# A change to a kernel

A Trainium2 kernel in raw Bass. Each change is traced through the code before it is run; then its result is given, and at the end why.

## The inputs

From the reference program:

~~~python
kernel_name = 'mk_conv_attn_hybrid_d2_conv_nhwc128_8b78d5'
~~~

The reference program's inputs, by name, type and shape:

~~~text
x: float32 [4, 32, 128, 128]
L0_conv_key_w: float32 [1, 16, 16, 9, 2]
L0_conv_key_skip_w: float32 [1, 16]
L0_conv_key_skip_b: float32 [16]
L0_conv_query_w: float32 [1, 16, 16, 9, 2]
L0_conv_query_skip_w: float32 [1, 16]
L0_conv_query_skip_b: float32 [16]
L0_conv_value_w: float32 [1, 16, 16, 9, 2]
L0_conv_value_skip_w: float32 [1, 16]
L0_conv_value_skip_b: float32 [16]
L0_conv_proj_w: float32 [16, 1, 32, 17, 2]
L0_conv_proj_skip_w: float32 [16, 1]
L0_conv_proj_skip_b: float32 [1]
L0_conv_norm1_g: float32 [1]
L0_conv_norm1_b: float32 [1]
L0_conv_attn_norm_g: float32 [1]
L0_conv_attn_norm_b: float32 [1]
L0_conv_norm2_g: float32 [1]
L0_conv_norm2_b: float32 [1]
L0_conv_mixer_w1: float32 [1, 1, 32, 17, 2]
L0_conv_mixer_skip_w1: float32 [1, 1]
L0_conv_mixer_skip_b1: float32 [1]
L0_conv_mixer_norm_g1: float32 [1]
L0_conv_mixer_norm_b1: float32 [1]
L0_conv_mixer_w2: float32 [1, 1, 32, 17, 2]
L0_conv_mixer_skip_w2: float32 [1, 1]
L0_conv_mixer_skip_b2: float32 [1]
L0_conv_mixer_norm_g2: float32 [1]
L0_conv_mixer_norm_b2: float32 [1]
L0_conv_mixer_out_g: float32 [1]
L0_conv_mixer_out_b: float32 [1]
L1_attn_rotation_params: float32 [16384]
L1_attn_entangle_params: float32 [16384]
L1_attn_Wq: float32 [128, 128]
L1_attn_Wk: float32 [128, 128]
L1_attn_Wv: float32 [128, 128]
L1_ffn_router_w: float32 [128, 8]
L1_ffn_router_b: float32 [8]
L1_ffn_expert_w: float32 [8, 128, 128]
L1_ffn_expert_b: float32 [8, 128]
~~~

## The kernel

This version passes the check below. Parts that the changes do not touch are left out, as marked.

~~~python
from contextlib import ExitStack
import numpy as np
import concourse.bass as bass
from concourse import mybir
F32 = mybir.dt.float32
F32R = mybir.dt.float32r
F16 = mybir.dt.float16
ALU = mybir.AluOpType
ACT = mybir.ActivationFunctionType
AX = mybir.AxisListType
P = 128
NB, NT, NH, NW = 4, 32, 128, 128
NI = NB * NT
HEADS = 16
# ... lines 15 to 17 left out
FM = 2 * K17
ROWS = 2 * K17
NM = ROWS * K17
MT = [(m, min(P, NM - m)) for m in range(0, NM, P)]
LOWT = 4
HC = 34
GRP = 4
# ... lines 25 to 29 left out
PIX = NH * NW
# ... lines 31 to 36 left out
EXPERTS = 8
SCALARS = ['L0_conv_norm1_g', 'L0_conv_norm1_b', 'L0_conv_attn_norm_g', 'L0_conv_attn_norm_b',
# ... lines 39 to 42 left out
def tables():
# ... lines 44 to 49 left out
    idft[:K17] = np.cos(2 * np.pi * k * n.T / P)
    idft[K17:FM] = np.sin(2 * np.pi * k * n.T / P)
    twice = np.where(np.arange(P) % K17 > 0, 2.0, 1.0)[:, None]
    batch = np.kron(np.eye(NB), np.ones((NT, NT))) / NT
    low = np.zeros((ROWS, K17))
    low[0:8, 1:9] = 2
# ... lines 56 to 63 stand in the diff
    var[:, 1:, 0, 0] = 0.5
    tie = np.arange(EXPERTS)[None, :] < np.arange(EXPERTS)[:, None]
    axis = np.full(P, P ** -0.5)
    axis[P - 1] -= 1.0
    house = np.eye(P) - 2.0 / (axis @ axis) * np.outer(axis, axis)
    house[:, P - 1] = 0.0
    pick = np.zeros((P, 2))
    pick[P - 1, 0] = 1.0
    def on_all(a):
        return np.broadcast_to(a.reshape(1, -1), (P, a.size))
    three = np.zeros((P, 3, P))
# ... lines 75 to 81 stand in the diff
        where[name] = (at, at + a.shape[1])
        at += a.shape[1]
    return np.concatenate([a for _, a in parts], 1).astype(np.float32), where
class Names(dict):
    def __getattr__(self, name):
        return self[name]
# ... lines 88 to 92 left out
    def step(self, ins):
        ins.then_inc(self.sem, 1)
        self.n += 1
        self.eng.wait_ge(self.sem, self.off + self.n)
    def enter(self, it, per):
        self.before, self.per = self.n, per
# ... lines 99 to 103 left out
def reached(eng, sem, value):
    if not (isinstance(value, int) and value <= 0):
        eng.wait_ge(sem, value)
def over(ap, axis, n):
    shape = list(ap.shape)
    return ap.unsqueeze(axis).to_broadcast(shape[:axis] + [n] + shape[axis:])
def semaphores(nc, held, stage, names):
    made = {n: nc.alloc_semaphore(f"{stage}_{n}") for n in names.split()}
    held.extend(made.values())
    return Names(made)
def memory(nc, ctx, where):
    m = Views()
    def sb(scope, name, shape, dtype=F32):
        return scope.enter_context(nc.sbuf_tensor(name, shape, dtype))
# ... lines 118 to 120 left out
    m.ident = keep[:, 0:P]
    m.tie = keep[:, slice(*where['tie'])].rearrange("p (i j) -> p i j", i=EXPERTS)
    m.house = keep[:, slice(*where['house'])]
    m.pick = keep[:, slice(*where['pick'])]
# ... lines 125 to 128 left out
    m.col = small[:, 144:176]
    m.gram = small[:, 176:208]
    m.pair = [ctx.enter_context(nc.psum_tensor(f"banks_{i}", [P, 1024], F32))[:, :] for i in range(4)]
    m.ps = [m.pair[i // 2][:, i % 2 * 512:i % 2 * 512 + 512] for i in range(8)]
    shared = sb(ctx, "row_stats_and_image_stage", [P, 2 * GRP * NW])
    m.st = shared[:, 0:6 * NI].rearrange("p (t s) -> p t s", s=6)
    with ExitStack() as l0:
# ... lines 136 to 138 left out
        def tab(name, rows=P):
# ... lines 140 to 143 left out
        m.rows, m.cols, m.batch, m.low, m.var = tab('rows', FM), tab('cols', FM), tab('batch'), tab('low'), tab('var')
        pair = sb(l0, "pair", [P, 2, 2 * NM])
        m.wraw = pair[0:64, 0, :].rearrange("p (r k c) -> p r k c", r=ROWS, c=2)
        m.weff = pair[0:64, 1, :].rearrange("p (c m) -> p c m", c=2)
        m.feat = pair[:, 0, :].rearrange("p (x y) -> p x y", x=FM)
# ... lines 149 to 160 left out
        m.modes = sb(l0, "modes", [P, 2, NM])
        r = sb(l0, "transposed", [P, 1920])
        m.turned = r[:, :]
        m.modesT = r[:, 0:1280].rearrange("p (k c t) -> p k c t", k=5, c=2)
        m.wT = r[:, 1280:1920].rearrange("p (k c h) -> p k c h", k=5, c=2)
# ... lines 166 to 180 left out
    m.half33 = b[:, 0:P * FQ].rearrange("p (t x) -> p t x", t=P)
    m.threes = m.coef.rearrange("p x y -> p (x y)")[:, 0:3 * P]
    m.three = m.threes.rearrange("p (j h) -> p j h", j=3)[0:3 * FM]
    m.square = m.a[:, :, :].rearrange("p a b -> p (a b)")[:, 0:FM * FM]
    m.spreadc, m.shift, m.row8 = m.turned[:, 1408:1536], m.turned[:, 1536:1664], m.turned[0:1, 1664:1792]
    m.slots = b[:, 8448:8448 + SLOTS * GRP * NW].rearrange("p (s t w) -> p s t w", s=SLOTS, t=GRP)
# ... lines 187 to 195 stand in the diff
                               for i in range(3))
    m.dcq = b[0:1, 12804:13316].rearrange("p (h s) -> p h s", h=HEADS)
    m.dck = b[0:1, 13316:15364].rearrange("p (h t) -> p h t", h=HEADS)
    m.wk = b[:, 15364:16384]
    m.zprod = [v.rearrange("p (k h t) -> p k h t", k=4, h=4)
# ... lines 201 to 212 left out
        m.wt = sb(l1, "weights", [P, 2, QW])
# ... lines 214 to 235 left out
        m.both = sb(l1, "both_maps", [P, 3 * D])
# ... lines 237 to 251 left out
        m.pb = sb(l2, "scaled", [P, 3, 4, D])
        m.half = sb(l2, "scaled_halves", [P, 2, 2, D])
# ... lines 254 to 266 left out
def stage_tokens(nc, held, m, ins, const):
    s = semaphores(nc, held, "tokens", "dft tables x0 x1 x2 x3 weights cleared scalars v sums averaged added rooted split "
# ... lines 269 to 280 left out
    inside, mean, var, rstd, _ = m.norms
    wide = m.wide
    ready, shift = wide[:, 0:P], wide[:, P:2 * P]
# ... lines 284 to 287 left out
    with nc.Block() as block:
        @block.sync
        def _(sp):
            for g in range(NG):
                if g >= SLOTS:
                    sp.wait_ge(s.first, g - SLOTS + 1)
                sp.dma_start(m.slots[:, g % SLOTS], cols[:, g * GRP:g * GRP + GRP, :]).then_inc(slot[g % SLOTS], 16)
                if g in (3, 6, 9, 12):
                    q = g // 3 - 1
# ... lines 297 to 303 stand in the diff
            pool.tensor_copy(m.rowsH, m.three).then_inc(s.split, 1)
            pool.tensor_copy(m.colsH, m.cols).then_inc(s.split, 1)
            pool.wait_ge(s.split, 2)
            pool.tensor_tensor(m.rowsL, m.three, m.rowsH, ALU.subtract).then_inc(s.split, 1)
            pool.tensor_tensor(m.colsL, m.cols, m.colsH, ALU.subtract).then_inc(s.split, 1)
            pool.wait_ge(s.split, 4)
        @block.scalar
        def _(act):
            def scalar(i):
                src = ins[SCALARS[i]]
                if len(src.shape) == 2:
                    src = src.rearrange("a b -> (a b)")
                act.dma_start(m.sc[:, i:i + 1], src.partition_broadcast(P)).then_inc(s.scalars, 16)
            def conv(i):
# ... lines 318 to 320 left out
                if n == 'proj':
                    w = ins['L0_conv_proj_w'][:, 0]
                    act.dma_start(m.wraw[48:64, 0:16], w[:, 0:16]).then_inc(s.weights, 16)
                    act.dma_start(m.wraw[48:64, K17 + 1:ROWS], w[:, 31:15:-1]).then_inc(s.weights, 16)
# ... lines 325 to 328 left out
                act.dma_start(m.wraw[16 * i:16 * i + 16, 0:8, 0:9], w[:, 0:8]).then_inc(s.weights, 16)
                act.dma_start(m.wraw[16 * i:16 * i + 16, K17 + 1:K17 + 9, 0:9], w[:, 15:7:-1]).then_inc(s.weights, 16)
# ... lines 331 to 334 left out
            act.wait_ge(s.cleared, 1)
            with nc.allow_non_contiguous_dma(reason="skip weights and biases, a few numbers"):
                for g in range(NG):
                    act.wait_ge(s.first, g + 1)
                    act.copy(m.half33[:, g * GRP:g * GRP + GRP, :],
                             m.ps[g % 4][:, 0:GRP * FQ].rearrange("p (t x) -> p t x", t=GRP)).then_inc(s.copied, 1)
# ... lines 341 to 344 left out
                    if g == 28:
                        act.wait_ge(s.added, 1)
                        act.activation(rstd, var, ACT.Sqrt).then_inc(s.rooted, 1)
                    if g == 30:
                        act.wait_ge(s.added, 2)
                        act.activation(m.col[:, 4:5], m.col[:, 3:4], ACT.Sqrt).then_inc(s.rooted, 1)
# ... lines 351 to 359 left out
            act.wait_ge(s.weights, 16 * 8)
            act.wait_ge(s.scalars, 16 * (len(SCALARS) + 7))
        @block.tensor
        def _(pe):
            pe.wait_ge(s.dft, 16)
            for g in range(NG):
# ... lines 366 to 371 left out
                if g == 25:
                    pe.wait_ge(s.tables, 48)
                    pe.wait_ge(s.sums, 1)
                    pe.matmul(m.ps[4][:, 0:32], m.batch, total, start=True, stop=True).then_inc(s.averaged, 1)
                if g == 27:
                    pe.wait_ge(s.sums, 2)
                    pe.matmul(m.ps[5][:, 0:32], m.batch, var, start=True, stop=True).then_inc(s.averaged, 1)
            pe.wait_ge(s.spread, 1)
            pe.matmul(m.ps[6][:, 0:NB], ready, m.ident[:, 0:P:NT], start=True, stop=True)
            pe.matmul(m.ps[6][:, NB:2 * NB], shift, m.ident[:, 0:P:NT], start=True, stop=True).then_inc(s.picked, 1)
# ... lines 382 to 393 left out
        def _(vec):
# ... lines 395 to 412 left out
            vec.tensor_scalar(var, m.ps[5][:, 0:32], EPS, None, ALU.add).then_inc(s.added, 1)
# ... lines 414 to 416 left out
            vec.tensor_copy(shift.rearrange("p (g k) -> p g k", k=4), over(mean, 2, 4)).then_inc(s.spread, 1)
# ... lines 418 to 434 left out
            vec.wait_ge(s.copied, NG)
# ... lines 436 to 455 left out
def load_mixer(eng, m, ins, i, sem):
    w = ins[f'L0_conv_mixer_w{i}'][0, 0]
    eng.dma_start(m.mixw[:, 0:16], w[0:16].partition_broadcast(P)).then_inc(sem, 16)
    eng.dma_start(m.mixw[:, K17 + 1:ROWS], w[31:15:-1].partition_broadcast(P)).then_inc(sem, 16)
def form_modes(vec, c, feat, modes, k):
    f = feat.rearrange("p (a x) (b y) -> p a x b y", a=2, b=2)
    cc, cs, sc, ss = (f[:, a, 0:K17, b, 0:K17] for a in (0, 1) for b in (0, 1))
    re, im = (modes[:, i].rearrange("p (r k) -> p r k", r=ROWS) for i in (0, 1))
    vec.tensor_tensor(re[:, 0:K17], cc, ss, ALU.subtract)
    vec.tensor_tensor(re[:, K17:ROWS], cc, ss, ALU.add)
    vec.tensor_tensor(im[:, K17:ROWS], sc, cs, ALU.subtract)
    c.step(vec.scalar_tensor_tensor(out=im[:, 0:K17], in0=sc, scalar=-1.0, in1=cs, op0=ALU.mult, op1=ALU.subtract))
def stage_modes(nc, held, m):
    s = semaphores(nc, held, "modes", "v modes weights high turned copied gram")
    R2 = 2.0 ** 0.5
    wt = m.weff.rearrange("p c (r k) -> p c r k", r=ROWS)
# ... lines 472 to 479 stand in the diff
    with nc.Block() as block:
        @block.vector
        def _(vec):
            c = Chain(vec, s.v)
            wre, wim = wt[:, 0], wt[:, 1]
            vec.tensor_copy(wre, m.wraw[:, :, :, 0])
            c.step(vec.tensor_copy(wim, m.wraw[:, :, :, 1]))
            pr, nr = wre[0:48, 1:9, 0], wre[0:48, K17 + 1:K17 + 9, 0]
            pi, ni = wim[0:48, 1:9, 0], wim[0:48, K17 + 1:K17 + 9, 0]
            even, odd = m.spare[0:48, 0:8], m.spare[0:48, 8:16]
            vec.tensor_tensor(even, pr, nr, ALU.add)
            c.step(vec.tensor_tensor(odd, pi, ni, ALU.subtract))
            vec.tensor_scalar(pr, even, 0.5, None, ALU.mult)
            vec.tensor_scalar(nr, even, 0.5, None, ALU.mult)
# ... lines 494 to 504 stand in the diff
            c.step(vec.tensor_scalar(h[:, :, 0:K33:32], f[:, :, 0:K33:32], by, R2, ALU.mult, ALU.mult))
            c.step(vec.tensor_scalar(h[:, 0, :], f[:, 0, :], by, R2, ALU.mult, ALU.mult))
            c.step(vec.tensor_scalar(h[:, 0, 0:K33:32], f[:, 0, 0:K33:32], by, None, ALU.mult))
            c.step(vec.memset(h[:, 32:66:33, :], 0.0))
            a1, a2, a3, a4 = (m.spare[:, 16 + 32 * i:48 + 32 * i] for i in range(4))
# ... lines 510 to 535 left out
        def _(pe):
            for i, bank in enumerate(banks):
                if i == 0:
                    pe.wait_ge(s.weights, 1)
                if bank[0][4] == 'modes':
                    pe.wait_ge(s.modes, 1)
# ... lines 542 to 544 left out
                mm.then_inc(s.turned, 1)
            pe.wait_ge(s.high, 1)
            for r, cs in enumerate(hbanks):
# ... lines 548 to 551 left out
                mm.then_inc(s.turned, 1)
            for k in range(HC):
                pe.wait_ge(s.copied, len(banks) + k // 4 + 1)
# ... lines 555 to 557 left out
        def _(act):
            for i, bank in enumerate(banks):
                act.wait_ge(s.turned, i + 1)
                for j, (_, n, dst, wide, _) in enumerate(bank):
                    ins = act.copy(dst, m.ps[i % NBK][0:n, j * P:j * P + wide])
                ins.then_inc(s.copied, 1)
            for r, cs in enumerate(hbanks):
                i = len(banks) + r
                act.wait_ge(s.turned, i + 1)
                act.copy(m.gramT[:, cs[0]:cs[-1] + 1, :].rearrange("p c t -> p (c t)"),
                         m.ps[i % NBK][:, 0:P * len(cs)]).then_inc(s.copied, 1)
def stage_weights(nc, held, m):
    s = semaphores(nc, held, "weights", "v")
    w = weight_views(m)
    with nc.Block() as block:
        @block.scalar
        def _(act):
            for g in range(16, 32):
                act.activation(m.a[:, :, g * 4:g * 4 + 4], m.a[:, :, g * 4:g * 4 + 4], ACT.Identity,
                               bias=m.back[:, g:g + 1], scale=m.rstd[:, g:g + 1])
        @block.vector
        def _(vec):
            c = Chain(vec, s.v)
# ... lines 581 to 599 stand in the diff
            vec.tensor_tensor(w.t3, pi, vi, ALU.mult)
            c.step(vec.tensor_tensor(w.t4, pr, pw, ALU.add))
            vec.tensor_tensor(w.t1, w.t1, w.t2, ALU.add)
            c.step(vec.tensor_tensor(w.t4, w.t4, vi, ALU.mult))
            vec.tensor_tensor(w.ur, w.t1, w.t3, ALU.subtract)
            c.step(vec.tensor_tensor(w.t2, pi, vr, ALU.mult))
# ... lines 606 to 610 left out
            c.step(vec.tensor_tensor(w.cg, sk[:, 0:16], sk[:, 16:32], ALU.mult))
            vec.tensor_scalar(w.cg, w.cg, 64.0, None, ALU.mult)
            c.step(vec.tensor_tensor(w.cm, sk[:, 32:48], sk[:, 48:64], ALU.mult))
            aq, ak = w.sum[0:1, 0, 0:16], w.sum[0:1, 0, 16:32]
            bq, bk = m.biases[0:1, 0:16], m.biases[0:1, 16:32]
            c.step(vec.scalar_tensor_tensor(out=w.r1[0:1], in0=aq, scalar=64.0, in1=bk, op0=ALU.mult, op1=ALU.mult))
# ... lines 617 to 623 stand in the diff
    w = Views()
    w.sum = m.wk[:, 0:240].rearrange("p (k h) -> p k h", k=5)
# ... lines 626 to 653 stand in the diff
            c.step(vec.tensor_tensor(m.score, m.ps[0][:, :].rearrange("p (h s) -> p h s", h=HEADS), m.score, ALU.add))
            c.step(vec.tensor_reduce(w.r1, m.score, AX.X, ALU.max))
            vec.tensor_tensor(m.score, m.score, over(w.r1, 2, NT), ALU.subtract).then_inc(s.sub, 1)
            vec.wait_ge(s.exp, 1)
# ... lines 658 to 729 stand in the diff
def stage_mix(nc, held, m, mix):
    s = semaphores(nc, held, "mix", "v mixed added stored xm odd used scaled summed free reduced turned copied low kept")
    w = weight_views(m)
    NCH = PIX // 512
    LOWS = [(0, 512), (512, 1024), (1024, FM * FM)]
# ... lines 735 to 740 stand in the diff
            for i, (lo, hi) in enumerate(LOWS):
                pe.matmul(m.ps[4 + i][:, 0:hi - lo], m.mixA, f0[:, lo:hi], start=True, stop=True).then_inc(s.low, 1)
            def spatial(n):
                reached(pe, s.added, n - 1)
                if n == 0:
                    pe.wait_ge(s.kept, len(LOWS))
# ... lines 747 to 762 stand in the diff
                    pe.wait_ge(s.used, len(steps))
                    pe.wait_ge(s.scaled, len(steps))
                reached(pe, s.copied, k - 2)
                for part in (0, 1):
                    mm = pe.transpose(m.ps[k % 3][:, part * P:part * P + n], m.modesT[0:n, k, part, :], m.ident[0:n, 0:n])
                mm.then_inc(s.turned, 1)
        @block.scalar
        def _(act):
            for i, (lo, hi) in enumerate(LOWS):
                act.wait_ge(s.low, i + 1)
                act.copy(f1[:, lo:hi], m.ps[4 + i][:, 0:hi - lo]).then_inc(s.kept, 1)
            for i, (k, q) in enumerate(steps):
                n = MT[k][1]
# ... lines 776 to 783 stand in the diff
                    act.copy(a[:, j * 512:j * 512 + 512], m.ps[6 + j % 2]).then_inc(s.added, 1)
            for k, (m0, n) in enumerate(MT):
                act.wait_ge(s.turned, k + 1)
                src = m.ps[k % 3][:, 0:2 * P].rearrange("p (c n) -> p c n", c=2)[:, :, 0:n]
                act.copy(m.modes[:, :, m0:m0 + n], src).then_inc(s.copied, 1)
        @block.sync
        def _(sp):
            for q in range(4):
                sp.wait_ge(s.added, NCH // 4 * (q + 1))
                sp.dma_start(mix[:, 32 * q:32 * q + 32, :], m.a[:, 32 * q:32 * q + 32, :]).then_inc(s.stored, 16)
            sp.wait_ge(s.stored, 64)
        @block.vector
        def _(vec):
            def reduce(k):
                n = MT[k][1]
                vec.wait_ge(s.summed, 4 * k + 4)
                for part in (0, 1):
                    e = vec.tensor_reduce(m.modesT[0:n, k, part, :], m.zsum[k % 2][0:n, part], AX.X, ALU.add)
# ... lines 802 to 812 stand in the diff
                if k and q == 1:
                    reduce(k - 1)
            reduce(len(MT) - 1)
            vec.wait_ge(s.reduced, len(MT))
            vec.wait_ge(s.copied, len(MT))
            form_coefficients(vec, m, m.modes[:, 0], m.modes[:, 1])
        @block.gpsimd
        def _(pool):
            for i, (k, q) in enumerate(steps):
                n = MT[k][1]
                pool.wait_ge(s.used, i + 1)
                pool.wait_ge(s.scaled, i + 1)
                if q == 0:
                    reached(pool, s.reduced, k - 1)
                re, im = (m.zsum[k % 2][0:n, part, :, 4 * q:4 * q + 4].rearrange("p t h -> p h t") for part in (0, 1))
                z = m.zprod[i % 4]
                pool.tensor_tensor(re, z[0:n, 0], z[0:n, 1], ALU.subtract)
                pool.tensor_tensor(im, z[0:n, 2], z[0:n, 3], ALU.add).then_inc(s.summed, 1)
def form_coefficients(vec, m, re, im):
    g = m.coef.rearrange("p (a x) (b y) -> p a x b y", a=2, b=2)
    re, im = (v.rearrange("p (r k) -> p r k", r=ROWS) for v in (re, im))
# ... lines 834 to 837 left out
    return vec.scalar_tensor_tensor(out=g[:, 0, :, 1], in0=ip, scalar=-1.0, in1=im_, op0=ALU.mult, op1=ALU.subtract)
# ... lines 839 to 856 left out
def stage_inverse(nc, held, m, kind, mix=None, ins=None):
    s = semaphores(nc, held, "inverse_" + kind, "in0 in1 in2 in3 v sized rooted total scaled turned high low first bhigh "
# ... lines 859 to 870 left out
    def first_mixer(pool):
        scratch = m.ft.rearrange("p x y -> p (x y)")
        zr, zi, t1, t2, wide = (scratch[:, NM * k:NM * k + (NM if k < 4 else 2 * NM)] for k in range(5))
        half = scratch[:, 0:FM * FM].rearrange("p (x y) -> p x y", x=FM)
# ... lines 875 to 880 left out
        pool.memset(m.mixw, 0.0).then_inc(s.cleared, 1)
# ... lines 882 to 888 left out
        re, im = (m.modes[:, i].rearrange("p (r k) -> p r k", r=ROWS) for i in (0, 1))
# ... lines 890 to 894 left out
        pool.wait_ge(s.weights, 32)
# ... lines 896 to 903 left out
        pool.wait_ge(s.turned, len(COEF_BANKS))
# ... lines 905 to 913 left out
    with nc.Block() as block:
        @block.sync
        def _(sp):
            if kind == 'proj':
                mix_img = mix.rearrange("t h w -> h t w")
                for q in range(QUADS):
                    if q >= 4:
                        sp.wait_ge(s.used, 3 * (q - 3))
                    t = slice(12 * q, min(NI, 12 * q + 12))
                    sp.dma_start(m.b[:, t, :], mix_img[:, t, :]).then_inc(arrived[q % 4], 16)
                    if q == 3:
                        sp.wait_ge(s.cleared, 1)
                        load_mixer(sp, m, ins, 1, s.weights)
            if kind == 'mix1':
# ... lines 928 to 934 left out
                sp.wait_ge(s.weights, 32)
        @block.gpsimd
        def _(pool):
            if kind == 'proj':
                first_mixer(pool)
            if kind == 'mix1':
                for b in range(len(sets)):
# ... lines 942 to 946 left out
                    pool.wait_ge(s.ready, b + 1)
# ... lines 948 to 953 left out
        def _(pe):
            def first(q):
# ... lines 956 to 960 left out
                for i, g in enumerate(range(4 * q, min(4 * q + 4, TRIPLES))):
                    n = min(3, NI - 3 * g)
                    part = m.ps[q % 2][0:n * FM, i * NW:i * NW + NW]
# ... lines 964 to 968 left out
            def second(b):
# ... lines 970 to 972 left out
                if b >= 4:
                    pe.wait_ge(s.used, b - 3)
                out = m.ps[2 + b % 4][:, 0:len(gs) * NW]
                part = slice(0, len(gs) * NW)
                pe.matmul(out, m.rowsH[:, j, :], m.halfH[:, q % 2, part], start=True, stop=False)
                pe.matmul(out, m.rowsL[:, j, :], m.halfH[:, q % 2, part], start=False, stop=False)
                pe.matmul(out, m.rowsH[:, j, :], m.halfL[:, q % 2, part], start=False, stop=True).then_inc(s.rows, 1)
            def forward(b):
                pe.wait_ge(s.ready, b + 1)
                if b >= 2:
                    pe.wait_ge(s.copied, b - 1)
# ... lines 984 to 987 left out
            if kind == 'proj':
                pe.wait_ge(s.sized, 1)
                pe.matmul(m.ps[0][:, 0:1], m.unity, m.col[:, 24:25], start=True, stop=True).then_inc(s.total, 1)
            for r, xs in enumerate(COEF_BANKS):
# ... lines 992 to 996 left out
                mm.then_inc(s.turned, 1)
# ... lines 998 to 1010 left out
        def _(act):
            def half(q):
                act.wait_ge(s.first, q + 1)
                if q >= 2:
                    act.wait_ge(s.rows, 3 * (q - 1))
# ... lines 1016 to 1020 left out
            def copied(b):
                act.wait_ge(s.forward, b + 1)
                n = width(b)
                act.copy(images(m.half17, b), m.ps[6 + b % 2][:, 0:n * FM].rearrange("p (t x) -> p t x", t=n))\
                    .then_inc(s.copied, 1)
# ... lines 1026 to 1033 left out
            if kind == 'proj':
                act.wait_ge(s.scaled, 1)
                act.activation(down, m.col[:, 27:28], ACT.Sqrt).then_inc(s.rooted, 1)
                act.wait_ge(s.scaled, 2)
            for r, xs in enumerate(COEF_BANKS):
                act.wait_ge(s.turned, r + 1)
                n = len(xs)
                dst = m.coefH[:, :, xs[0]:xs[0] + n].rearrange("p t x -> p x t")
                src = m.ps[2 + r % 6][0:FM, 0:n * P].rearrange("p (x t) -> p x t", x=n)
# ... lines 1043 to 1068 left out
        def _(vec):
            c = Chain(vec, s.v)
            def half(q):
# ... lines 1072 to 1126 left out
            for r, xs in enumerate(COEF_BANKS):
# ... lines 1128 to 1130 left out
                src = m.ps[2 + r % 6][0:FM, 0:n * P].rearrange("p (x t) -> p x t", x=n)
# ... lines 1132 to 1147 left out
def stage_factors(nc, held, m):
    s = semaphores(nc, held, "factors", "v ones sums summed added rooted row column scale")
    half = m.spare[:, 128:2176]
    ones, total, mean, var = m.spare[:, 0:P], half[:, 0:128], half[:, 128:256], half[:, 256:384]
    root, root2, t = half[:, 384:512], half[:, 512:640], half[:, 640:768]
    dev = half[:, 768:1024].rearrange("p (t k) -> p t k", k=2)
    bi2, prod = half[:, 1024:1152], m.spare[:, 2432:2432 + FM * FM]
# ... lines 1155 to 1229 left out
def stage_mixer(nc, held, m):
    s = semaphores(nc, held, "mixer", "v ones second sums summed added rooted spread rows")
    rounds = [(0, 12), (12, 24), (24, 34)]
    zr, zi, t1, t2 = (m.spare[:, NM * k:NM * k + NM] for k in range(4))
    wide, prod = m.spare[:, 4 * NM:4 * NM + FM * FM], m.spare[:, 0:FM * FM]
    ones = m.unity
    total, mean, t, var = (m.coef.rearrange("p x y -> p (x y)")[:, P * i:P * i + P] for i in range(4))
# ... lines 1237 to 1339 left out
    c.step(vec.scalar_tensor_tensor(out=dev, in0=q, scalar=1.0 / D, in1=dev, op0=ALU.mult, op1=ALU.add))
# ... lines 1341 to 1343 left out
def stage_maps(nc, held, m, ins):
# ... lines 1345 to 1347 left out
    raw, rawT, both, housed, housedT = m.raw, m.rawT, m.both, m.housed, m.housedT
    size, root, fs = m.size, m.root, m.fs
    with nc.Block() as block:
        @block.sync
        def _(sp):
            for i, n in enumerate(names):
                src = ins[n]
                if len(src.shape) == 1:
                    src = src.rearrange("(d e) -> d e", d=D)
# ... lines 1357 to 1387 left out
        def _(vec):
# ... lines 1389 to 1408 left out
            for i in range(3):
                part = housed[:, i * D:i * D + D]
# ... lines 1411 to 1436 left out
QW = 1024
QN = SEQ // QW
# ... lines 1439 to 1469 left out
def stage_attention(nc, held, m):
# ... lines 1471 to 1474 left out
    use = side_uses()
# ... lines 1476 to 1479 left out
        bank, _, freed, n = side(key)
# ... lines 1481 to 1484 left out
        bank, filled, _, n = side(key)
# ... lines 1486 to 1489 left out
    with nc.Block() as block:
        @block.tensor
        def _(pe):
            def scores(t):
# ... lines 1494 to 1502 left out
                part = slice(k * P, k * P + P)
# ... lines 1504 to 1522 left out
            def turn(n, low):
# ... lines 1524 to 1527 left out
                src = m.vL if low else m.vH
# ... lines 1529 to 1546 left out
            def query(c, h):
                pe.wait_ge(s.turned, 4 * c + 4)
                bank = begin(pe, ('query', c, h))
                part = slice(c % QN * QW + 512 * h, c % QN * QW + 512 * h + 512)
# ... lines 1551 to 1554 left out
            def result(c, j):
                pe.wait_ge(s.split, 2 * c + 1 + (j > 0))
                bank = begin(pe, ('result', c, j))
                for i, n in enumerate(tiles(j)):
                    part = slice(n * P, n * P + P)
# ... lines 1560 to 1634 left out
        def _(vec):
            def turned(n, low, i):
# ... lines 1637 to 1666 left out
            def query_low(c, h):
                bank = side(('query', c, h))[0]
                q, part = c % 2, slice(512 * h, 512 * h + 512)
# ... lines 1670 to 1768 left out
        def _(pool):
            done = 0
# ... lines 1771 to 1792 left out
            def split(c, i):
                h, part = i // 2, slice(i // 2 * 512, i // 2 * 512 + 512)
# ... lines 1795 to 1828 left out
BATCHES = [3, 5, 8, 8, 8]
# ... lines 1830 to 1844 left out
def stage_ffn(nc, held, m, ins, out):
# ... lines 1846 to 1860 left out
    with nc.Block() as block:
# ... lines 1862 to 1877 left out
        def _(pe):
# ... lines 1879 to 1884 left out
            def logit(t):
# ... lines 1886 to 1890 left out
                for j in range(GRP):
                    at = ((t - first[k]) * GRP + j) * 2 * EXPERTS
                    part, cols = m.ps[6][:, at:at + 2 * EXPERTS], slice(EXPERTS * D, EXPERTS * D + 2 * EXPERTS)
# ... lines 1894 to 1932 left out
        def _(act):
            def normed(t, tiles):
# ... lines 1935 to 1937 left out
                for j in tiles:
                    img = t * GRP + j
                    e = act.activation(m.ln[:, t % 4, j, 0:D - 1], m.b[:, img, 0:D - 1], ACT.Identity,
                                       scale=m.fac[:, 1, img:img + 1], bias=m.fac[:, 2, img:img + 1])
# ... lines 1942 to 1948 left out
            def exps_of(k):
                act.wait_ge(s.shifted, k + 1)
                part = m.ex[:, 0:BATCHES[k] * GRP, :]
                act.activation(part, part, ACT.Exp).then_inc(s.exp, 1)
            def scaled(n):
# ... lines 1954 to 1957 left out
                for e in range(4):
                    o = act.activation(m.pb[:, n % 3, e, :], m.ps[ABANK[n % 2]][:, e * D:e * D + D], ACT.Copy,
                                       scale=m.gate[:, n, 4 + e:5 + e])
# ... lines 1961 to 2104 left out
def build(nc, ins, const, where, out, upto=99):
    with ExitStack() as ctx:
        mix = nc.dram_tensor("mixed_scratch", (NI, NH, NW), F32, kind="Internal").ap()
        m = memory(nc, ctx, where)
        held = []
# ... lines 2110 to 2136 left out
def kernel(**inputs):
# ... lines 2138 to 2140 left out
    arrays, ins = {}, {}
    for name in NAMES:
        a = np.ascontiguousarray(inputs[name])
        arrays[f"in_{name}"] = a
        ins[name] = nc.dram_tensor(f"in_{name}", a.shape, mybir.dt.from_np(a.dtype), kind="ExternalInput").ap()
# ... lines 2146 to 2152 left out
~~~

## The check

Each version is built for the chip and then run in the instruction-level simulator with its race detector on. The run must end, and the outputs must be finite and agree with the reference within bounds. A version can fail by a data race, a semaphore race, a deadlock, NaN or inf, wrong values, a read of memory that it has not written, or a refusal by the build. The simulator fills memory that was never written with NaN and refuses most reads of bytes that still belong to an earlier tile. The race detector takes semaphore waits and drains, with what follows from them, as order. Queue order serves between TensorE's matmuls and transposes, except in the row-tile case below; on another engine it does not order a compute instruction's write after an earlier compute instruction's read, whatever the distance. It also counts as data races, when nothing orders them, two engines on one PSUM bank and 32-partition quadrant, reads included; two matmuls from different row tiles of one tiling mode into one bank and quadrant; and two Pool instructions in which different Q7 cores both read or both write the same 16 partitions, the cores being counted from each operand's start partition. A wait on an engine's compute instruction covers its earlier compute instructions. Most reads of SBUF or PSUM bytes last written under another tensor's name are refused, padding included.

## Change 1, to the kernel above

~~~diff
--- before.py
+++ after.py
@@ -56,8 +56,11 @@
     low[K17 + 1:K17 + 9, 1:9] = 2
     low[1:9, 0] = 2
     low[0, 0] = 1
-    lowm = np.zeros(P * len(MT))
-    lowm[:NM] = 64 * low.ravel()
+    few = np.zeros((P, 2))
+    for j, (re, im) in enumerate(((1, 0), (0, 1), (1, 0), (0, -1))):
+        for i in range(9):
+            few[9 * j + i] = 64 * low[i, 0] * re, 64 * low[i, 0] * im
+    assert low.sum() == 2 * 136 + 1 and (low[0:8, 1:9] == 2).all() and (low[18:26, 1:9] == 2).all()
     var = np.zeros((2, K17, 2, K17))
     var[:, 1:, :, 1:] = 1
     var[0, 0, :, 1:] = 2
@@ -75,7 +78,7 @@
     for j in range(3):
         three[FM * j:FM * j + FM, j] = idft[:FM]
     parts = [('ident', np.eye(P)), ('tie', on_all(tie)), ('house', house), ('pick', pick), ('dft', dft), ('rows', idft), ('cols', idft * twice),
-             ('batch', batch), ('low', lowm.reshape(len(MT), P).T), ('var', on_all(var)),
+             ('batch', batch), ('low', few), ('var', on_all(var)),
              ('three', three.reshape(P, 3 * P))]
     at, where = 0, {}
     for name, a in parts:
@@ -187,9 +190,19 @@
     m.wide = m.mixw.rearrange("p r k c -> p (r k c)")[:, 0:2 * P]
     m.prod = b[:, 0:8192].rearrange("p (k h t) -> p k h t", k=4, h=HEADS)
     m.hg = b[:, 8448:8448 + FQ * FQ]
-    m.probT = b[:, 8448:10496].rearrange("p (h t) -> p h t", h=HEADS)
-    m.probD = b[:, 0:2048].rearrange("p (h t) -> p h t", h=HEADS)
-    m.mixD = b[:, 2048:2176]
+    m.few = b[:, 8448:10496].rearrange("p (h t) -> p h t", h=HEADS)
+    m.probT = b[:, 8448:9472].rearrange("p (h t) -> p h t", h=HEADS)
+    m.probS = b[:, 9472:9984].rearrange("p (h t) -> p h t", h=HEADS)
+    few = m.feat.rearrange("p x y -> p (x y)")
+    m.fewW = few[0:64, 256:328].rearrange("p (c j i) -> p c j i", c=2, j=4)
+    m.fewX = few[:, 328:400].rearrange("p (s j i) -> p s j i", s=2, j=4)
+    m.wq = few[:, 0:256].rearrange("p (u c h) -> p u c h", u=2, c=2)
+    m.qk = few[:, 400:464].rearrange("p (u h) -> p u h", u=2)
+    m.pq = few[:, 464:592].rearrange("p (i u h) -> p i u h", i=4, u=2)
+    m.aA = few[:, 592:640].rearrange("p (i h) -> p i h", i=3)
+    m.aS = few[:, 640:656]
+    m.lowW = b[0:64, 0:256].rearrange("p (c m) -> p c m", c=2)
+    m.lowX = b[:, 256:512].rearrange("p (c m) -> p c m", c=2)
     m.mixT = b[:, 2176:2304]
     m.mixA = m.turned[:, 1280:1408]
     m.score, m.expo, m.prob = (b[:, 10496 + 512 * i:11008 + 512 * i].rearrange("p (h s) -> p h s", h=HEADS)
@@ -297,7 +310,7 @@
                     sp.dma_start(m.a[:, q * Q:q * Q + Q, :], x[:, q * Q:q * Q + Q, :]).then_inc(arrived[q], 16)
         @block.gpsimd
         def _(pool):
-            pool.memset(m.wraw, 0.0).then_inc(s.cleared, 1)
+            pool.memset(m.feat, 0.0).then_inc(s.cleared, 1)
             pool.memset(m.turned, 0.0)
             pool.memset(m.unity, 1.0)
             pool.wait_ge(s.tables, 48)
@@ -472,8 +485,10 @@
     jobs = []
     for k, (m0, n) in enumerate(MT):
         jobs += [(m.weff[:, cpt, m0:m0 + n], n, m.wT[0:n, k, cpt, :], 64, 'weights') for cpt in (0, 1)]
-    for k, (m0, n) in enumerate(MT):
-        jobs += [(m.modes[:, cpt, m0:m0 + n], n, m.modesT[0:n, k, cpt, :], P, 'modes') for cpt in (0, 1)]
+    jobs += [(m.lowW[:, cpt], P, m.wq[:, 0, cpt, :], 64, 'weights') for cpt in (0, 1)]
+    jobs += [(m.fewW[:, cpt].rearrange("p j i -> p (j i)"), 36, m.wq[0:36, 1, cpt, :], 64, 'weights') for cpt in (0, 1)]
+    jobs += [(m.lowX[:, cpt], P, m.modesT[:, 0, cpt, :], P, 'modes') for cpt in (0, 1)]
+    jobs += [(m.fewX[:, cpt].rearrange("p j i -> p (j i)"), 36, m.modesT[0:36, 1, cpt, :], P, 'modes') for cpt in (0, 1)]
     banks = [jobs[i:i + 2] for i in range(0, len(jobs), 2)]
     hbanks = [list(range(i, min(HC, i + 4))) for i in range(0, HC, 4)]
     NBK = 6
@@ -494,11 +509,27 @@
             vec.tensor_scalar(pi, odd, 0.5, None, ALU.mult)
             vec.tensor_scalar(ni, odd, -0.5, None, ALU.mult)
             c.step(vec.memset(wim[0:48, 0:1, 0], 0.0))
+            for cpt, half in ((0, wre), (1, wim)):
+                vec.tensor_copy(m.fewW[:, cpt], over(half[:, 0:9, 0], 1, 4))
+                pick = m.lowW[:, cpt].rearrange("p (a r k) -> p a r k", a=2, r=8)
+                vec.tensor_copy(pick[:, 0], half[:, 0:8, 1:9])
+                vec.tensor_copy(pick[:, 1], half[:, 18:26, 1:9])
             vec.drain().then_inc(s.weights, 1)
             form_modes(vec, c, m.ft, m.modes, K33)
             flat = m.modes.rearrange("p c m -> p (c m)")
             c.step(vec.tensor_scalar(flat, flat, m.col[:, 0:1], None, ALU.mult))
             c.step(vec.tensor_tensor(m.modes[:, 0, 0:1], m.modes[:, 0, 0:1], m.col[:, 1:2], ALU.add))
+            x0, x1 = (m.modes[:, part].rearrange("p (r k) -> p r k", r=ROWS)[:, 0:9, 0] for part in (0, 1))
+            for part in (0, 1):
+                v = m.modes[:, part].rearrange("p (r k) -> p r k", r=ROWS)
+                pick = m.lowX[:, part].rearrange("p (a r k) -> p a r k", a=2, r=8)
+                vec.tensor_copy(pick[:, 0], v[:, 0:8, 1:9])
+                vec.tensor_copy(pick[:, 1], v[:, 18:26, 1:9])
+            vec.tensor_copy(m.fewX[:, 0, 0], x0)
+            vec.tensor_copy(m.fewX[:, 0, 1:3], over(x1, 1, 2))
+            vec.tensor_copy(m.fewX[:, 0, 3], x0)
+            vec.tensor_copy(m.fewX[:, 1, 0:2], over(x0, 1, 2))
+            vec.tensor_copy(m.fewX[:, 1, 2:4], over(x1, 1, 2))
             vec.drain().then_inc(s.modes, 1)
             h, f, by = m.hg.rearrange("p (x y) -> p x y", x=FQ), m.ft, m.col[:, 0:1]
             c.step(vec.tensor_scalar(m.hg, m.ft.rearrange("p x y -> p (x y)"), by, 2.0, ALU.mult, ALU.mult))
@@ -581,19 +612,23 @@
             sk = m.skips
             n5 = len(MT)
             c.step(vec.tensor_tensor(w.sum, m.wT[:, :, 0, 0:48], over(sk[:, 0:48], 1, n5), ALU.add))
-            qr, kr, vr = w.sum[:, :, 0:16], w.sum[:, :, 16:32], w.sum[:, :, 32:48]
-            qi, ki, vi, pi = (m.wT[:, :, 1, 16 * i:16 * i + 16] for i in range(4))
+            vr = w.sum[:, :, 32:48]
+            vi, pi = (m.wT[:, :, 1, 16 * i:16 * i + 16] for i in (2, 3))
             v0, pr = m.wT[:, :, 0, 32:48], m.wT[:, :, 0, 48:64]
-            low = over(m.low, 2, HEADS)
-            vec.tensor_tensor(w.t1, qr, kr, ALU.mult)
-            vec.tensor_tensor(w.t2, qi, ki, ALU.mult)
-            vec.tensor_tensor(w.t3, qi, kr, ALU.mult)
-            c.step(vec.tensor_tensor(w.t4, qr, ki, ALU.mult))
-            vec.tensor_tensor(w.t1, w.t1, w.t2, ALU.add)
-            c.step(vec.tensor_tensor(w.t3, w.t3, w.t4, ALU.subtract))
-            vec.tensor_tensor(w.ar, w.t1, low, ALU.mult)
-            c.step(vec.tensor_tensor(w.ai, w.t3, low, ALU.mult))
-            c.step(vec.tensor_scalar(w.an, w.ai, -1.0, None, ALU.mult))
+            c.step(vec.tensor_tensor(m.qk, m.wq[:, :, 0, 0:32], over(sk[:, 0:32], 1, 2), ALU.add))
+            q0, k0, q1, k1 = m.qk[:, :, 0:16], m.qk[:, :, 16:32], m.wq[:, :, 1, 0:16], m.wq[:, :, 1, 16:32]
+            vec.tensor_tensor(m.pq[:, 0], q0, k0, ALU.mult)
+            vec.tensor_tensor(m.pq[:, 1], q1, k1, ALU.mult)
+            vec.tensor_tensor(m.pq[:, 2], q1, k0, ALU.mult)
+            c.step(vec.tensor_tensor(m.pq[:, 3], q0, k1, ALU.mult))
+            vec.tensor_tensor(m.pq[:, 0], m.pq[:, 0], m.pq[:, 1], ALU.add)
+            c.step(vec.tensor_tensor(m.pq[:, 2], m.pq[:, 2], m.pq[:, 3], ALU.subtract))
+            vec.tensor_scalar(m.aA[:, 0, :], m.pq[:, 0, 0], 128.0, None, ALU.mult)
+            vec.tensor_scalar(m.aA[:, 1, :], m.pq[:, 2, 0], 128.0, None, ALU.mult)
+            vec.tensor_scalar(m.aA[:, 2, :], m.pq[:, 2, 0], -128.0, None, ALU.mult)
+            c.step(vec.tensor_scalar(m.aS, m.pq[:, 0, 1], m.low[:, 0:1], None, ALU.mult))
+            c.step(vec.scalar_tensor_tensor(out=m.aS, in0=m.pq[:, 2, 1], scalar=m.low[:, 1:2], in1=m.aS,
+                                            op0=ALU.mult, op1=ALU.add))
             pw = over(sk[:, 48:64], 1, n5)
             vec.tensor_tensor(w.t1, v0, pw, ALU.mult)
             vec.tensor_tensor(w.t2, pr, vr, ALU.mult)
@@ -617,7 +652,7 @@
             c.step(vec.scalar_tensor_tensor(out=w.r2[0:1], in0=ak, scalar=64.0, in1=bq, op0=ALU.mult, op1=ALU.mult))
             c.step(vec.scalar_tensor_tensor(out=w.r3[0:1], in0=bq, scalar=64.0, in1=bk, op0=ALU.mult, op1=ALU.mult))
             vec.tensor_copy(m.dcq, over(w.r1[0:1], 2, NT))
-            c.step(vec.tensor_tensor(m.dck, over(m.modesT[0:1, 0, 0, :], 1, HEADS), over(w.r2[0:1], 2, P), ALU.mult))
+            c.step(vec.tensor_tensor(m.dck, over(m.modesT[0:1, 1, 1, :], 1, HEADS), over(w.r2[0:1], 2, P), ALU.mult))
             c.step(vec.tensor_tensor(m.dck, m.dck, over(w.r3[0:1], 2, P), ALU.add))
             c.step(vec.memset(w.one[0:1], 1.0))
 def weight_views(m):
@@ -626,28 +661,24 @@
     big = [m.wk[:, 240 + 80 * i:320 + 80 * i].rearrange("p (k h) -> p k h", k=5) for i in range(9)]
     w.ar, w.ai, w.an, w.ur, w.ui, w.t1, w.t2, w.t3, w.t4 = big
     w.cg, w.cm = m.wk[:, 960:976], m.wk[:, 976:992]
-    w.r1, w.mix = m.wk[:, 640:656], m.wk[:, 656:688]
+    w.r1, w.mix, w.mixT = m.wk[:, 640:656], m.wk[:, 656:688], m.wk[:, 688:720]
     w.r2, w.r3, w.one = m.wk[:, 720:736], m.wk[:, 800:816], m.wk[:, 880:912]
     return w
 def stage_scores(nc, held, m):
-    s = semaphores(nc, held, "scores", "v a p0 p1 p2 p3 used done sub exp cleared probs turned copied mixed mixc")
+    s = semaphores(nc, held, "scores", "v p0 p1 p2 p3 p4 done sub exp cleared mixed mixc")
     w = weight_views(m)
-    ready = [s.p0, s.p1, s.p2, s.p3]
-    left = [(w.ar, 0), (w.ai, 1), (w.ar, 1), (w.an, 0)]
+    ready = [s.p0, s.p1, s.p2, s.p3, s.p4]
+    left = [(0, 0), (1, 1), (0, 1), (2, 0)]
     with nc.Block() as block:
-        def operands(k, j):
-            a, part = left[j]
-            return over(m.modesT[:, k, part, :], 1, HEADS), over(a[:, k, :], 2, P)
+        def operands(j):
+            i, part = left[j]
+            return over(m.modesT[:, 0, part, :], 1, HEADS), over(m.aA[:, i, :], 2, P)
         @block.vector
         def _(vec):
             c = Chain(vec, s.v)
-            for k in range(LOWT):
-                for j in (0, 1):
-                    if k:
-                        vec.wait_ge(s.used, 4 * (k - 1) + j + 1)
-                    x, a = operands(k, j)
-                    vec.tensor_tensor(m.prod[:, j], x, a, ALU.mult).then_inc(ready[j], 1)
-            sh = [HEADS, NT]
+            for j in (0, 1):
+                x, a = operands(j)
+                vec.tensor_tensor(m.prod[:, j], x, a, ALU.mult).then_inc(ready[j], 1)
             gram = over(m.gram, 1, HEADS)
             c.step(vec.tensor_tensor(m.score, gram, over(w.cg, 2, NT), ALU.mult))
             vec.wait_ge(s.done, 1)
@@ -658,72 +689,56 @@
             c.step(vec.tensor_reduce(w.r1, m.expo, AX.X, ALU.add))
             c.step(vec.reciprocal(w.r1, w.r1))
             c.step(vec.tensor_tensor(m.prob, m.expo, over(w.r1, 2, NT), ALU.mult))
+            c.step(vec.transpose(m.probS.rearrange("p h t -> p (h t)"), m.prob.rearrange("p h s -> p (h s)")))
             vec.wait_ge(s.cleared, 2)
             for b in range(NB):
                 q = slice(NT * b, NT * b + NT)
-                ins = vec.tensor_copy(m.probD[q, :, NT * b:NT * b + NT], m.prob[q])
-            ins.then_inc(s.probs, 1)
+                vec.tensor_copy(m.probT[q, :, NT * (b % 2):NT * (b % 2) + NT], m.probS[q])
             c.step(vec.tensor_tensor(m.score, m.prob, over(w.cm, 2, NT), ALU.mult))
             c.step(vec.tensor_reduce(w.mix, m.score.rearrange("p h s -> p s h"), AX.X, ALU.add))
+            c.step(vec.transpose(w.mixT, w.mix))
             for b in range(NB):
                 q = slice(NT * b, NT * b + NT)
-                ins = vec.tensor_copy(m.mixD[q, NT * b:NT * b + NT], w.mix[q])
-            ins.then_inc(s.probs, 1)
-            vec.wait_ge(s.mixed, 1)
-            c.step(vec.tensor_copy(m.mixT, m.ps[5][:, 0:P]))
-            vec.scalar_tensor_tensor(out=m.mixA, in0=m.ps[5][:, 0:P], scalar=m.col[:, 0:1], in1=m.ident,
+                ins = vec.tensor_copy(m.mixT[q, NT * b:NT * b + NT], w.mixT[q])
+            c.step(ins)
+            vec.scalar_tensor_tensor(out=m.mixA, in0=m.mixT, scalar=m.col[:, 0:1], in1=m.ident,
                                      op0=ALU.mult, op1=ALU.add)
             vec.tensor_scalar(m.row8, m.unity[0:1, :], m.col[0:1, 8:9], None, ALU.mult)
             vec.tensor_scalar(m.spreadc, m.unity, m.col[:, 1:2], None, ALU.mult).then_inc(s.mixc, 1)
-            vec.wait_ge(s.mixed, 2)
+            vec.wait_ge(s.mixed, 1)
             c.step(vec.tensor_copy(m.shift, m.ps[6][:, 0:P]))
         @block.gpsimd
         def _(pool):
-            for k in range(LOWT):
-                if k:
-                    pool.wait_ge(s.used, 4 * (k - 1) + 3)
-                x, a = operands(k, 2)
-                pool.tensor_tensor(m.prod[:, 2], x, a, ALU.mult).then_inc(ready[2], 1)
+            x, a = operands(2)
+            pool.tensor_tensor(m.prod[:, 2], x, a, ALU.mult).then_inc(ready[2], 1)
+            pool.tensor_tensor(m.few[0:36], over(m.modesT[0:36, 1, 0, :], 1, HEADS), over(m.aS[0:36], 2, P), ALU.mult)\
+                .then_inc(ready[4], 1)
             pool.wait_ge(s.done, 1)
-            pool.memset(m.probD, 0.0).then_inc(s.cleared, 1)
-            pool.memset(m.mixD, 0.0).then_inc(s.cleared, 1)
+            pool.memset(m.probT, 0.0).then_inc(s.cleared, 1)
+            pool.memset(m.mixT, 0.0).then_inc(s.cleared, 1)
         @block.scalar
         def _(act):
-            for k in range(LOWT):
-                if k:
-                    act.wait_ge(s.used, 4 * (k - 1) + 4)
-                a, part = left[3]
-                for h in range(HEADS):
-                    ins = act.activation(m.prod[:, 3, h, :], m.modesT[:, k, part, :], ACT.Copy, scale=a[:, k, h:h + 1])
-                ins.then_inc(ready[3], 1)
+            for h in range(HEADS):
+                ins = act.activation(m.prod[:, 3, h, :], m.modesT[:, 0, 0, :], ACT.Copy, scale=m.aA[:, 2, h:h + 1])
+            ins.then_inc(ready[3], 1)
+            act.activation(m.col[:, 14:15], m.col[:, 0:1], ACT.Exp)
             act.wait_ge(s.sub, 1)
             act.activation(m.expo, m.score, ACT.Exp).then_inc(s.exp, 1)
-            for i in range(4):
-                act.wait_ge(s.turned, i + 1)
-                act.copy(m.probT[:, 4 * i:4 * i + 4, :].rearrange("p h t -> p (h t)"), m.ps[1 + i][:, :])\
-                    .then_inc(s.copied, 1)
         @block.tensor
         def _(pe):
-            for k in range(LOWT):
-                for j in range(4):
-                    pe.wait_ge(ready[j], k + 1)
-                    for b in range(NB):
-                        q = slice(NT * b, NT * b + NT)
-                        mm = pe.matmul(m.ps[0][q, :], m.modesT[:, k, j // 2, q], m.prod[:, j, :, q],
-                                       start=(k == 0 and j == 0), stop=False)
-                    mm.then_inc(s.used, 1)
+            for i, j in enumerate((0, 2, 3, 1, 4)):
+                pe.wait_ge(ready[j], 1)
+                for b in range(NB):
+                    q = slice(NT * b, NT * b + NT)
+                    if j == 4:
+                        pe.matmul(m.ps[0][q, :], m.modesT[0:36, 1, 1, q], m.few[0:36, :, q], start=False, stop=False)
+                    else:
+                        pe.matmul(m.ps[0][q, :], m.modesT[:, 0, j // 2, q], m.prod[:, j, :, q], start=(i == 0), stop=False)
             for b in range(NB):
                 q = slice(NT * b, NT * b + NT)
-                pe.matmul(m.ps[0][q, :], m.modesT[0:1, 0, 0, q], m.dcq, start=False, stop=False)
+                pe.matmul(m.ps[0][q, :], m.modesT[0:1, 1, 1, q], m.dcq, start=False, stop=False)
                 mm = pe.matmul(m.ps[0][q, :], w.one[0:1], m.dck[:, :, q], start=False, stop=True)
             mm.then_inc(s.done, 1)
-            pe.wait_ge(s.probs, 1)
-            for h in range(HEADS):
-                mm = pe.transpose(m.ps[1 + h // 4][:, (h % 4) * P:(h % 4) * P + P], m.probD[:, h, :], m.ident)
-                if h % 4 == 3:
-                    mm.then_inc(s.turned, 1)
-            pe.wait_ge(s.probs, 2)
-            pe.transpose(m.ps[5][:, 0:P], m.mixD, m.ident).then_inc(s.mixed, 1)
             pe.wait_ge(s.mixc, 1)
             pe.matmul(m.ps[6][:, 0:P], m.spreadc, m.mixT, start=True, stop=False)
             pe.matmul(m.ps[6][:, 0:P], m.unity[0:1, :], m.row8, start=False, stop=True).then_inc(s.mixed, 1)
@@ -735,6 +750,9 @@
     f0, f1 = (v.rearrange("p x y -> p (x y)") for v in (m.feat0, m.feat))
     steps = [(k, q) for k in range(len(MT)) for q in range(4)]
     a = m.a[:, :, :].rearrange("p a b -> p (a b)")
+    def spectral(i, part):
+        v = m.pair[(2 * i + 1 - part) % 3].rearrange("p (a x) -> p a x", a=2)[:, :, 0:256]
+        return v.rearrange("p a (h t) -> p h a t", h=4)
     with nc.Block() as block:
         @block.tensor
         def _(pe):
@@ -747,16 +765,21 @@
                 pe.matmul(m.ps[6 + n % 2], m.mixA, a[:, n * 512:n * 512 + 512], start=True, stop=True).then_inc(s.mixed, 1)
             for i, (k, q) in enumerate(steps):
                 m0, n = MT[k]
-                if i == 2:
+                if i == 1:
                     pe.wait_ge(s.kept, len(LOWS))
-                reached(pe, s.used, i - 2)
-                reached(pe, s.scaled, i - 2)
-                for part in (0, 1):
-                    mm = pe.matmul(m.ps[2 * (i % 3) + part][0:n, :], m.modes[:, part, m0:m0 + n],
-                                   m.probT[:, 4 * q:4 * q + 4, :], start=True, stop=True)
-                mm.then_inc(s.xm, 1)
-                for j in range(2 * i, min(2 * i + 2, NCH)):
-                    spatial(j)
+                for part in (1, 0):
+                    if part:
+                        reached(pe, s.used, i - 1)
+                    else:
+                        reached(pe, s.odd, i)
+                        reached(pe, s.scaled, i)
+                    for half in (0, 1):
+                        rows = slice(64 * half, 64 * half + 64)
+                        mm = pe.matmul(spectral(i, part)[0:n, :, half, :], m.modes[rows, part, m0:m0 + n],
+                                       m.probT[rows, 4 * q:4 * q + 4, :], start=True, stop=True)
+                    mm.then_inc(s.xm, 1)
+                    if 2 * i + 1 - part < NCH:
+                        spatial(2 * i + 1 - part)
             for k, (m0, n) in enumerate(MT):
                 pe.wait_ge(s.reduced, k + 1)
                 if k == 0:
@@ -776,8 +799,8 @@
                 act.wait_ge(s.odd, i + 1)
                 reached(act, s.summed, i - 3)
                 for h in range(4):
-                    o = act.activation(m.zprod[i % 4][0:n, 3, h, :], m.ps[2 * (i % 3) + 1][0:n, h * P:h * P + P], ACT.Copy,
-                                       scale=w.ur[0:n, k, 4 * q + h:4 * q + h + 1])
+                    o = act.activation(m.zprod[i % 4][0:n, 3, h, :].rearrange("p (a t) -> p a t", a=2),
+                                       spectral(i, 1)[0:n, h], ACT.Copy, scale=w.ur[0:n, k, 4 * q + h:4 * q + h + 1])
                 o.then_inc(s.scaled, 1)
                 for j in range(2 * i, min(2 * i + 2, NCH)):
                     act.wait_ge(s.mixed, j + 1)
@@ -802,11 +825,12 @@
                 e.then_inc(s.reduced, 1)
             for i, (k, q) in enumerate(steps):
                 n = MT[k][1]
-                vec.wait_ge(s.xm, i + 1)
                 reached(vec, s.summed, i - 3)
                 for j, part, u in ((1, 1, w.ui), (0, 0, w.ur), (2, 0, w.ui)):
-                    src = m.ps[2 * (i % 3) + part][0:n, :].rearrange("p (h t) -> p h t", h=4)
-                    ins = vec.tensor_tensor(m.zprod[i % 4][0:n, j], src, over(u[0:n, k, 4 * q:4 * q + 4], 2, P), ALU.mult)
+                    vec.wait_ge(s.xm, 2 * i + 2 - part)
+                    z = m.zprod[i % 4][0:n, j].rearrange("p h (a t) -> p h a t", a=2)
+                    by = over(over(u[0:n, k, 4 * q:4 * q + 4], 2, 2), 3, 64)
+                    ins = vec.tensor_tensor(z, spectral(i, part)[0:n], by, ALU.mult)
                     if j == 1:
                         ins.then_inc(s.odd, 1)
                 ins.then_inc(s.used, 1)
~~~

### Trace

1. Hunks in order.
- `tables`: `low` becomes a [128, 2] table `few`; the constant narrows from 5 to 2 columns.
- `memory`: new views in `b` (`few` 8448:10496, `probT` 8448:9472, `probS` 9472:9984, `lowW` 0:256, `lowX` 256:512) and in `feat` (`wq` 0:256, `fewW` 256:328, `fewX` 328:400, `qk` 400:464, `pq` 464:592, `aA` 592:640, `aS` 640:656).
- `stage_tokens`: `s.cleared` memset covers `m.feat`, not `m.wraw`.
- `stage_modes`: 18 transpose jobs, 9 banks; new vector copies before both drains.
- `stage_weights`: q/k products from `wq`; `dck` reads `modesT[0:1, 1, 1]`.
- `stage_scores`: one pass of five operand groups; vector transposes; `s.mixed` counts 1.
- `stage_mix`: `spectral` over `m.pair`, 64-row matmuls, `s.xm` twice per step, new waits.

2. Sizes. K17 = 17, FM = ROWS = 34, NM = 578, five MT tiles (last n = 66). `pair` is [128, 2, 1156]; `feat` is 34×34 = 1156, the whole of `pair[:, 0]`, so the memset covers `wraw` and also partitions 64:128. The table assert: 128 + 128 + 16 + 1 = 273 = 2·136 + 1. It holds.

3. Do the `feat` views destroy `wraw` too early? `wre`, `wim` copy out of `wraw`, ending in `c.step`, whose wait covers both reads. `fewW` is written after that step; `wq` is written by scalar copies after `s.turned`, hence after `s.weights`. The new copies read `wre`/`wim` after `c.step(vec.memset(wim...))`, which covers the four unstepped `tensor_scalar` writes. Ordered.

4. Are `lowW`, `lowX` in `b[0:512]` free? `m.half33` occupied that range in `stage_tokens`; its readers are in left-out lines of that earlier block. `hg` starts at 8448, apart. The definitions of `m.ft`, `m.spare`, `m.gramT` are left out. The copies into `lowX`/`fewX` follow two `c.step` writes of `modes`, and `vec.drain().then_inc(s.modes, 1)` publishes them. Banks 0–4 `wT`, 5–6 `wq`, 7–8 modes; `bank[0][4] == 'modes'` picks 7 and 8, and the counts use `len(banks)`. The bank-reuse wait is left out.

5. Who writes `m.wq[36:128, 1]`, read by `m.qk`? The job writes only 0:36. Offsets 128:256: partitions 64:128 hold the new memset's zero, partitions 36:64 hold `wraw` data, all under tensor `pair` and finite. `aS` there is scaled by `low` rows that are 0, and only `aS[0:36]` is used. `modesT[:, 0]` is fully written; `modesT[0:36, 1]` is read only on 0:36. No unwritten read.

6. Values. Old score: ar·x0s·x0t + ai·x0s·x1t + ar·x1s·x1t − ai·x1s·x0t (s stationary, t moving). For `few`, stationary is `fewX[:, 1]` = (x0, x0, x1, x1), moving `fewX[:, 0]` = (x0, x1, x1, x0), coefficients (re, im, re, −im): term for term the same. Column-0 modes have index 17i, matching `low[i, 0]`. The 128 others carry 64·2 = 128, in the same order in `lowW` and `lowX`. `modesT[0:1, 1, 1]` is j = 0, i = 0 of `fewX[:, 1]`, x0 of mode 0, the old `modesT[0:1, 0, 0]`. Agreement.

7. `stage_weights` neighbours. `pq[:, 0] + pq[:, 1]` follows a step; `aA` follows the step on `pq[:, 2]`; `aS` is stepped twice. No write follows an unordered read.

8. `stage_scores` PSUM. Only i = 0 has `start=True`, one per quadrant q, clearing that quadrant alone. Do the 36-row matmuls clash with others in bank 0? All start at partition 0, row tile 0. `few` is overwritten by `pool.memset(m.probT)` only after `s.done`; `probS` lies inside `few` and is written after vector's `wait_ge(s.done, 1)`.

9. Pool cores. `prod[:, 2]` then `few[0:36]`: operands start at partition 0, so each core keeps its own 16 partitions. The two memsets likewise.

10. Transposes. The Trainium skill ("VectorE: DVE Perf Modes") states the vector transpose works in 32×32 blocks. `prob` [128, 16·32] gives `probS[(b, s), h, t]`, which is the old block-diagonal transpose per batch. `w.mixT` at `wk` 688:720 fits between `mix` and `r2`. `mixT` is cleared under `s.cleared` 2, stepped, read by `mixA`; `s.mixc` covers it for PE. The extra `Exp` writes `col[:, 14:15]`; other users of that column are left out.

11. `spectral` banks. Part 1 uses pair (2i)%3, part 0 pair (2i+1)%3: i = 0: 0, 1; i = 1: 2, 0; i = 2: 1, 2; i = 19: 2, 0. `a` splits 1024 columns into two banks; half 0 writes the first, half 1 the second, 4×64 = 256 columns each. Column a·64 + t equals the old token order.

12. Row tiles. The check counts two matmuls from different row tiles of one tiling mode in one bank and quadrant as a race when nothing orders them. Half 0 (rows 0:64) always goes to the even bank, half 1 to the odd: different banks at once. Earlier full-row writers (`LOWS` in banks 4–6) are ordered by `s.kept` ≥ 3 at i = 1, the first use of pair 2.

13. Reuse waits. Part 1 of step i takes the pair of part 0 at step i−2, read only by vector (j = 0, 2): `used` ≥ i−1 covers it. Part 0 of step i takes the pair of part 1 at step i−1, read by vector and scalar: `odd` ≥ i, `scaled` ≥ i. At i = 1: `odd` 1, `scaled` 1, pair 0 free. At i = 10: part 1 in pair 2 needs `used` 9, step 8's part 0 in pair 17%3 = 2. Scalar reads part 1 after `s.odd` ≥ i+1; vector's other reads are in another pair. `xm`: 2i+1 after part 1, 2i+2 after part 0, as waited.

14. Deadlock? PE at step i: part 1, spatial(2i) needs `added` ≥ 2i−1; scalar's step i−1 copies 2i−2, 2i−1 after `mixed` 2i−1, 2i, both issued in PE step i−1. Part 0 needs `scaled` i, issued before those copies. spatial(0) needs `kept` 3, which scalar gives first. From i = 16 no spatial remains. The final transposes wait `used` and `scaled` 20. No cycle.

15. Operand legality. `z`, `spectral`, `by` have three free dims; one PSUM input only. Copies `probT[q]`, `probS[q]` share start partitions. The matmul output is strided [n, 4, 64] inside one bank, operands starting at partition 64, a legal tile position.

16. Forecast. No fault follows from the printed lines. The riskiest new access is the pair of row-tile matmuls into `spectral`, closed by the `a=2` split into separate banks and by `reached(pe, s.odd, i)`, `reached(pe, s.scaled, i)`. Remaining doubt lies in left-out aliases of `b`, `feat` and `col`, and in builder acceptance of new shapes. A pass is expected.

Verdict before the run: it passes the check (chance of passing: 72 in 100).

### Result

The version passed the check. It also gave the right result on a Trainium2 chip.

## Why change 1 passed

A near version failed with a data race:

~~~text
PsumBankConflict: PSUM bank conflict (core 0): Activation READ(banks_0) and the earlier DVE READ(banks_0) both use PSUM bank 0, partitions 0-31, and nothing orders them: the earlier instruction is DVE instruction #303 and engine Activation is only synchronized with DVE instructions through #301.
Prior Instruction I-1697 : DVE TensorTensor out=[dt.float32@images_b_set+1024:[[16384, 128], [1, 512]]] in=[dt.float32@banks_0_set:[[1024, 128], [64, 4], [512, 2], [1, 64]], dt.float32@images_b_set+15924:[[16384, 128], [1, 4], [0, 2], [0, 64]]] op=AluOpType.mult  update:S[mix_used]++1
[cut]
~~~

From that version to this one (the hunks that bear on the fault; 2 others are left out):

~~~diff
--- before.py
+++ after.py
@@ -751,7 +751,7 @@
     steps = [(k, q) for k in range(len(MT)) for q in range(4)]
     a = m.a[:, :, :].rearrange("p a b -> p (a b)")
-    def spectral(i, part, h=None):
-        v = m.pair[i % 3].rearrange("p (a c h t) -> p h a c t", a=2, c=2, h=4)[:, :, :, part, :]
-        return v if h is None else v[:, h]
+    def spectral(i, part):
+        v = m.pair[(2 * i + 1 - part) % 3].rearrange("p (a x) -> p a x", a=2)[:, :, 0:256]
+        return v.rearrange("p a (h t) -> p h a t", h=4)
     with nc.Block() as block:
         @block.tensor
@@ -766,16 +766,19 @@
             for i, (k, q) in enumerate(steps):
                 m0, n = MT[k]
-                if i == 2:
+                if i == 1:
                     pe.wait_ge(s.kept, len(LOWS))
-                reached(pe, s.used, i - 2)
-                reached(pe, s.scaled, i - 2)
-                for part in (0, 1):
+                for part in (1, 0):
+                    if part:
+                        reached(pe, s.used, i - 1)
+                    else:
+                        reached(pe, s.odd, i)
+                        reached(pe, s.scaled, i)
                     for half in (0, 1):
                         rows = slice(64 * half, 64 * half + 64)
-                        mm = pe.matmul(m.ps[2 * (i % 3) + half][0:n, 256 * part:256 * part + 256], m.modes[rows, part, m0:m0 + n],
+                        mm = pe.matmul(spectral(i, part)[0:n, :, half, :], m.modes[rows, part, m0:m0 + n],
                                        m.probT[rows, 4 * q:4 * q + 4, :], start=True, stop=True)
-                mm.then_inc(s.xm, 1)
-                for j in range(2 * i, min(2 * i + 2, NCH)):
-                    spatial(j)
+                    mm.then_inc(s.xm, 1)
+                    if 2 * i + 1 - part < NCH:
+                        spatial(2 * i + 1 - part)
             for k, (m0, n) in enumerate(MT):
                 pe.wait_ge(s.reduced, k + 1)
~~~

The weakest place is `stage_mix`, where the Vector and Scalar engines both read the spectral products out of PSUM. The message counts two engines reading one bank and quadrant with nothing ordering them as a conflict. The Trainium skill's page "PSUM — Partial Sum Buffer" agrees: a ScalarE read against a VectorE read collides, even on disjoint columns.

In the near version `spectral` took both parts from `m.pair[i % 3]`, at columns `256 * part`. For step i's Vector reads Scalar waits only on `act.wait_ge(s.odd, i + 1)` (its `reached(act, s.summed, i - 3)` concerns earlier steps), and `s.odd` is raised after j = 1. The Vector reads for j = 0 and 2 come afterwards on the same banks. The message shows this: I-1697 is DVE #303, updates `mix_used` (the j = 2 read of `banks_0`), and Activation is synchronized only through #301, the j = 1 read.

The passing version indexes `m.pair[(2 * i + 1 - part) % 3]`. At i = 0, part 1 lies in pair 0 (banks 0 and 1) and part 0 in pair 1 (banks 2 and 3). Vector reads part 1 only at j = 1, which `s.odd` covers. Reuse is guarded by `reached(pe, s.used, i - 1)`, `reached(pe, s.odd, i)` and `reached(pe, s.scaled, i)`. The kernel before the change had the same protection through banks `2 * (i % 3) + part`.

The trace in hindsight. Step 13 decided it: Scalar reads part 1 after `s.odd` ≥ i+1, and Vector's other reads lie in another pair. Step 16 ranked the row-tile matmuls as riskiest, while the near version broke on the Vector-against-Scalar reads. One detail is false: step 15 calls the matmul output strided, but `spectral(i, part)[0:n, :, half, :]` steps by 64 over h and by 1 over 64 values of t, so it is 256 adjoining columns of one bank, as step 11 counts. Steps 4 (readers of `half33`, the bank-reuse wait, `m.ft`, `m.spare`, `m.gramT`) and 10 (other users of `col[:, 14:15]`) rested on left-out lines. Step 15's legality of the operands that start at partition 64 was asserted, not shown. The pass settles those aliases and the builder's acceptance for the check, and the chip run confirms the values.

To carry over. When a change repacks matmul outputs that both VectorE and ScalarE read, list the banks each read touches. Check that the Scalar wait covers the last Vector read of those banks, since separate columns of one bank and quadrant still conflict.
